# A change to a kernel

A Trainium2 kernel in raw Bass. Each change is traced through the code before it is run; then its result is given, and at the end why.

## The inputs

The reference program's inputs, by name, type and shape:

~~~text
x: float32 [128, 128, 128]
adj: float32 [128, 128, 128]
L0_gnn_epsilon: float32 []
L0_gnn_W1: float32 [128, 512]
L0_gnn_b1: float32 [512]
L0_gnn_rms_weight: float32 [512]
L0_gnn_W2: float32 [512, 128]
L0_gnn_b2: float32 [128]
L0_ffn_gate_w: float32 [128, 16]
L0_ffn_gate_b: float32 [16]
L0_ffn_w1: float32 [16, 128, 256]
L0_ffn_b1: float32 [16, 256]
L0_ffn_w2: float32 [16, 256, 128]
L0_ffn_b2: float32 [16, 128]
L0_ffn_gamma: float32 [128]
L0_ffn_beta: float32 [128]
~~~

## The kernel

This version passes the check below. Parts that the changes do not touch are left out, as marked.

~~~python
import concourse.bass as bass
from concourse import mybir
from contextlib import ExitStack
P = 128
NB = 128
GB = 4
NG = NB // GB
D = 128
H = 512
HC = H // P
E = 16
TOPK = 2
F = 256
FC = F // P
TOK = NB * P
ROW = D + 4
TILE = 256
TH = TILE // P
CAP = TOK + TILE
RING = 3
# ... lines 21 to 27 stand in the diff
SEGS = (2, 4, 6, 9, 12, 15, 18, 21, 25, FULL_AT)
NS = len(SEGS) + 2
LAG = 3
MIX_FROM = max(FIRST + 4 * min(c for c in SEGS if c > g) + E - 1 + LAG - 4 * g for g in range(FULL_AT))
MIXED = (NT - MIX_FROM) // GB
# ... lines 33 to 39 stand in the diff
LN_EPS = 1e-5
RMS_EPS = 1e-6
def gnn_moe(nc, x, adj_t, eps, w1, b1, rms_w, w2, b2, gate_w, gate_b, w_exp, w2_exp, b2_exp, gamma, beta, out):
    fp32, bf16, i32, u32 = mybir.dt.float32, mybir.dt.bfloat16, mybir.dt.int32, mybir.dt.uint32
    ALU, ACT, AX = mybir.AluOpType, mybir.ActivationFunctionType, mybir.AxisListType
    dispatched = nc.dram_tensor("dispatched", [(E + 1) * CAP, ROW], fp32, kind="Internal").ap()
    results = nc.dram_tensor("results", [NT * TILE, D], fp32, kind="Internal").ap()
# ... lines 47 to 49 left out
    with ctx:
        def sb(name, shape, dt=fp32):
            return ctx.enter_context(nc.sbuf_tensor(name, shape, dt))
# ... lines 53 to 60 left out
        before = sb("before", [P, P], bf16)
        iota_e = sb("iota_e", [P, E], i32)
        base_i = sb("base_i", [P, E], i32)
        base_e = sb("base_e", [P, E])
        iota_ti = sb("iota_ti", [P, 2], i32)
        iota_t = sb("iota_t", [P, 2])
        eps_sb = sb("eps_sb", [P, 1])
        w1_sb = sb("w1_sb", [P, H])
        w2_sb = sb("w2_sb", [P, HC, D])
        b1_sb = sb("b1_sb", [P, HC])
# ... lines 71 to 77 stand in the diff
        ln_eps4 = sb("ln_eps4", [P, 1])
        rms_eps = sb("rms_eps", [P, 1])
        gram = sb("gram", [P, D])
# ... lines 81 to 89 left out
        xs = sb("xs", [P, NB, D])
# ... lines 91 to 99 left out
        prod = sb("prod", [P, GB * P])
        rms_r = sb("rms_r", [GB, RING, P])
        rms_b = sb("rms_b", [P, RING, GB * P])
        rows = sb("rows", [P, RING, GB, TOPK, ROW])
# ... lines 104 to 113 left out
        slot_i = sb("slot_i", [P, RING, GB * TOPK], i32)
        slots = sb("slots", [P, NG, GB * TOPK])
        place = sb("place", [P, NG, GB * TOPK], i32)
        above_i = sb("above_i", [P, E], i32)
# ... lines 118 to 121 left out
        tot = sb("tot", [P, E])
        hist = sb("hist", [P, FULL_AT, GB, E], bf16)
        nt_i = sb("nt_i", [P, 2, NS, E], i32)
# ... lines 125 to 140 stand in the diff
        away = sb("away", [P, E])
        need = sb("need", [1, NS - 1], i32)
        need_f = sb("need_f", [1, 1])
        done_w = sb("done_w", [1, LAG])
        run2 = sb("run2", [P, 2, 3 * E])
        pick = sb("pick", [P, 2 * E])
        room = work[:, :, :, :].rearrange("p a b c -> p (a b c)")
# ... lines 148 to 151 left out
        table = sb("table", [1, NT + RING2, 3], i32)
        pad_row = sb("pad_row", [1, E], i32)
        pad = sb("pad", [P, TH, ROW])
        tin = sb("tin", [P, RING2, TH, ROW])
        wts = sb("wts", [P, RING2, WROW])
        w2_all = sb("w2_all", [P, FC, E * D])
        tut = sb("tut", [P, 2, TILE])
        hid = sb("hid", [P, 2, FC, TILE])
# ... lines 160 to 165 stand in the diff
        results_by_part = results.rearrange("(p a) d -> p a d", p=P)
        g3 = xn
        o3 = agg[:].rearrange("p k (j d) -> p k j d", d=D)
        bank = [ctx.enter_context(nc.psum_tensor(f"bank{k}", [P, 512], fp32)) for k in range(8)]
        h_ps, agg_ps, out_ps, q_ps, misc_ps = bank[0:4], bank[4], bank[5], bank[6], bank[7]
        tut_ps, hid_ps, exp_ps = bank[0:2], bank[2:4], bank[4:6]
# ... lines 172 to 233 left out
        b2_cut = sem("b2_cut")
# ... lines 235 to 243 left out
        padded = sem("padded")
        tin_in = ring_of("tin_in", RING2)
        wts_in = ring_of("wts_in", RING2)
# ... lines 247 to 254 left out
        t_out = sem("t_out")
        t_kept = ring_of("t_kept", RING2)
# ... lines 257 to 272 left out
        def count(i, n, per=1, each=RING):
            return per * n if i is None else i * (per * each) + per * n
        def has(i, g, n=NG):
            return i is not None or 0 <= g < n
        def pipeline(eng, step, first, lead, turns, last, each=RING):
            for t in range(first, lead):
                step(None, t)
            with eng.Fori(0, turns) as i:
                for k in range(each):
                    step(i, lead + k)
# ... lines 283 to 296 stand in the diff
                if turn < MIXED:
                    post_step(turn, (quarter,))
# ... lines 299 to 303 left out
        def pad_rows(r):
            return dispatched[bass.ds(r, TILE), :].rearrange("(p a) w -> p a w", a=TH)
        block = ctx.enter_context(nc.Block())
        @block.sync
        def _(sp):
            sp.dma_start(w1_sb[:], w1).then_inc(w1_in, 16)
            sp.dma_start(b1_sb[:], b1).then_inc(w1_in, 16)
            def step(i, t):
                g = t + 7
                if has(i, g):
                    k = g % RING
                    if g >= RING:
                        sp.wait_ge(bn_done[0], count(i, g - RING + 1))
                    b = count(i, g, GB)
                    sp.dma_start(xs[:, bass.ds(b, GB), :], x[:, bass.ds(b, GB), :]).then_inc(x_in[k], 16)
                g = t + 5
                if has(i, g):
                    k = g % RING
                    if g >= RING:
                        sp.wait_ge(agg_done, count(i, g - RING + 1))
                    sp.dma_start(adj_sb[:, k], adj_t[:, bass.ds(count(i, g, GB), GB), :]).then_inc(adj_in[k], 16)
                g = t + 1
                if has(i, g):
                    k = g % RING
                    sp.wait_ge(rb_out, count(i, g + 1))
                    sp.dma_start(r_row[k], rms_r[:, k, :]).then_inc(r_moved[k], 16)
                    sp.wait_ge(r_moved[k], count(i, g // RING + 1, 16, 1))
                    sp.dma_start(rms_b[:, k], r_row[k].rearrange("j n -> (j n)").partition_broadcast(P))\
                        .then_inc(rb_in[k], 16)
                if i is None and t == -5:
                    sp.dma_start(w2_sb[:], w2).then_inc(mid_in, 16)
                if i is None and t == 0:
                    sp.wait_ge(made2, N_MADE2)
                if has(i, t, NT * TILE // P // BLANK):
                    sp.dma_start(results_by_part[:, bass.ds(count(i, t, BLANK), BLANK), :], blank).then_inc(zeroed, 16)
            pipeline(sp, step, *P1)
            sp.wait_ge(b2_cut, 1)
            sp.dma_start(b2_split.rearrange("k (e d) -> e k d", d=D), b2e_part[:]).then_inc(b2_moved, 16)
            sp.wait_ge(b2_moved, 16)
# ... lines 343 to 381 stand in the diff
            for r in starts:
                sp.dma_start(pad_rows(r), pad[:]).then_inc(padded, 16)
            sp.wait_ge(table_done, 1)
            sp.wait_ge(kept_done, 1)
            def all_dispatched():
# ... lines 387 to 400 stand in the diff
                tile_step(None, t)
                turn, quarter = divmod(t - MIX_FROM, GB)
# ... lines 403 to 406 left out
            for k in range(RING):
                sp.wait_ge(stored[k], 16 * len(range(k, NG, RING)))
        @block.gpsimd
        def _(pool):
# ... lines 411 to 420 left out
            nc.gpsimd.memset(rows[:], 0.0).then_inc(ini2, 1)
            nc.gpsimd.memset(pad[:], 0.0).then_inc(ini2, 1)
            nc.gpsimd.memset(carry[:, 0], 0.0).then_inc(made2, 1)
            nc.gpsimd.iota(iota_e[:], pattern=[[1, E]], base=0, channel_multiplier=0).then_inc(made2, 1)
            nc.gpsimd.iota(base_i[:], pattern=[[CAP, E]], base=0, channel_multiplier=0).then_inc(made2, 1)
            nc.gpsimd.iota(above_i[:], pattern=[[CAP, E]], base=CAP, channel_multiplier=0).then_inc(made2, 1)
            nc.gpsimd.memset(tout[:], 0.0).then_inc(made2, 1)
# ... lines 428 to 431 left out
            for values, full, back in ((cap_t[:], CAP_T, (1 - E) * CAP_T), (jump[:, 1], 1, 1 - E)):
                nc.gpsimd.memset(values[:, :, 0:E - 1], float(full)).then_inc(made2, 1)
                nc.gpsimd.memset(values[:, 0:NS - 1, E - 1:E], float(back)).then_inc(made2, 1)
                nc.gpsimd.memset(values[:, NS - 1:NS, E - 1:E], float(full)).then_inc(made2, 1)
            nc.gpsimd.memset(hot[:], 0.0).then_inc(made2, 1)
            pool.wait_ge(made2, N_MADE2)
            def step(i, t):
                g = t - 3
                if has(i, g):
                    k = g % RING
                    pool.wait_ge(slot_done, count(i, g + 1))
                    pool.wait_ge(tanh_done, count(i, g + 1))
                    pool.nop(nofuse=True)
                    for n in range(GB * TOPK):
                        nc.gpsimd.indirect_dma_start(
                            dispatched, bass.IndirectOffsetOnAxis(slot_i[:, k, n:n + 1], 0),
                            rows[:, k, n // TOPK, n % TOPK, :], None).then_inc(scattered[k], 16)
# ... lines 449 to 451 left out
            _, needs = nc.values_load_multi_w_load_instructions(
                need[0:1, :], engines=[mybir.EngineType.Pool], min_val=FIRST, max_val=NT + LAG)
            for g in range(NG):
                if g == 0 or g in SEGS:
                    pool.wait_ge(t_out, needs[len([c for c in SEGS if c <= g])])
# ... lines 457 to 461 left out
                for n in range(GB * TOPK):
                    nc.gpsimd.indirect_dma_start(
                        moe_of(g)[:, n // TOPK, n % TOPK, :], None, results,
                        bass.IndirectOffsetOnAxis(place[:, g, n:n + 1], 0)).then_inc(moe_in[g % RINGM], 16)
        @block.tensor
        def _(pe):
# ... lines 468 to 482 left out
            def step(i, t):
# ... lines 484 to 572 left out
                if has(i, g):
                    pe.wait_ge(prod_done, count(i, g + 1))
                    for j in range(GB):
                        last = nc.tensor.matmul(q_ps[:, j:j + 1], prod[:, j * P:(j + 1) * P], ones_f[:],
                                                start=True, stop=True)
                    last.then_inc(ms_done, 1)
                if i is None and t == EARLY_STEP:
# ... lines 580 to 586 left out
                if has(i, g):
                    if i is None and g == 0:
# ... lines 589 to 594 left out
                if i is None and t == NG - 1:
# ... lines 596 to 600 left out
                    last.then_inc(past_done, 1)
            pipeline(pe, step, *P1[:3], NG)
# ... lines 603 to 609 stand in the diff
                if has(i, n, NT):
                    k = n % RING2
                    pe.wait_ge(tin_in[k], count(i, n // RING2 + 1, 16, 1))
                    if n >= 2:
                        pe.wait_ge(t_ut, count(i, n - 1, 1, RING2))
                    for a in range(TH):
                        last = nc.tensor.transpose(tut_ps[n % 2][:, a * P:(a + 1) * P], tin[:, k, a, 0:D],
                                                   ident[:])
                    last.then_inc(t_tr, 1)
                n = t
                if has(i, n, NT):
                    k = n % RING2
                    pe.wait_ge(wts_in[k], count(i, n // RING2 + 1, 16, 1))
                    pe.wait_ge(t_ut, count(i, n + 1, 1, RING2))
                    if n >= 2:
                        pe.wait_ge(t_relu, count(i, n - 1, 1, RING2))
                    for c in range(FC):
                        last = nc.tensor.matmul(hid_ps[n % 2][:, c * TILE:(c + 1) * TILE],
                                                wts[:, k, c * P:(c + 1) * P], tut[:, n % 2, :],
                                                start=True, stop=True)
                    last.then_inc(t_h, 1)
                n = t - 1
                if has(i, n, NT):
                    k = n % RING2
                    pe.wait_ge(t_relu, count(i, n + 1, 1, RING2))
                    if n >= 2:
                        pe.wait_ge(t_out, count(i, n - 1, 1, RING2))
                    nc.tensor.matmul(exp_ps[n % 2][:, 0:TH * D].rearrange("p (a d) -> p a d", d=D), ones_b[0:3, :],
                                     b2e[0:3, bass.ds(e, D)].unsqueeze(1).broadcast_to([3, TH, D]),
                                     start=True, stop=False)
                    for a in range(TH):
                        for c in range(FC):
                            last = nc.tensor.matmul(exp_ps[n % 2][:, a * D:(a + 1) * D],
                                                    hid[:, n % 2, c, a * P:(a + 1) * P],
                                                    w2_all[:, c, bass.ds(e, D)],
                                                    start=False, stop=(a == TH - 1 and c == FC - 1))
                    last.then_inc(t_o, 1)
            step(None, NG)
# ... lines 648 to 653 left out
            tile_step(None, -1)
            tile_step(None, 0)
            step(None, NG + 1)
            tile_step(None, 1)
            step(None, NG + 2)
            tile_step(None, 2)
            pe.wait_ge(carry_done, NG)
            pe.wait_ge(slote_done, NG)
            pe.wait_ge(ms_out, NG)
            for j in range(GB):
# ... lines 664 to 683 stand in the diff
            act.dma_start(rms_sb[:], rms_w).then_inc(eps_in, 16)
            act.dma_start(gw_sb[:], gate_w).then_inc(mid_in, 16)
            act.dma_start(b2_sb[:], b2.partition_broadcast(P)).then_inc(mid_in, 16)
            act.dma_start(gb_sb[:], gate_b.partition_broadcast(P)).then_inc(mid_in, 16)
            act.dma_start(b2e_sb[:], b2_exp).then_inc(late_in, 16)
            act.dma_start(gamma_sb[:], gamma.partition_broadcast(P)).then_inc(late_in, 16)
# ... lines 690 to 696 stand in the diff
                    nc.scalar.activation(sd[:, 0, g % RING, :], bn[:, 0, g % RING, :, 2], ACT.Sqrt,
                                         bias=ln_eps[:, 0:1], scale=1.0 / D).then_inc(sd_done[0], 1)
# ... lines 699 to 708 left out
                if i is None and 2 <= t < 2 + FC:
# ... lines 710 to 717 left out
                if has(i, g):
                    k = g % RING
                    if i is None and g == 0:
# ... lines 721 to 725 left out
                    for j in range(GB):
                        last = nc.scalar.activation(
                            rows[:, k, j, :, 0:D],
                            xs[:, bass.ds(count(i, g, GB) + j, 1), :].broadcast_to([P, TOPK, D]),
# ... lines 730 to 736 left out
                if has(i, g):
# ... lines 738 to 742 left out
                    for j in range(GB):
                        last = nc.scalar.activation(
                            xn[:, k, j, :],
# ... lines 746 to 751 stand in the diff
                    nc.scalar.activation(ut[:], misc_ps[:, :], ACT.Copy).then_inc(ut_out, 1)
                def half_gap(g):
                    act.wait_ge(gap_done, count(i, g + 1))
                    gap = rows[:, g % RING, :, :, D + 1:D + 2].rearrange("p j c o -> p (j c o)")
# ... lines 756 to 766 left out
            pipeline(act, step, *P1[:3], NG)
            def tile_step(i, t):
                n = t
                if has(i, n, NT):
                    k = n % RING2
                    if n >= 2:
                        act.wait_ge(t_o, count(i, n - 1, 1, RING2))
                    act.wait_ge(t_h, count(i, n + 1, 1, RING2))
                    for c in range(FC):
                        last = nc.scalar.activation(
                            hid[:, n % 2, c, :], hid_ps[n % 2][:, c * TILE:(c + 1) * TILE], ACT.Relu,
# ... lines 778 to 795 stand in the diff
                    if half == 0:
                        if g >= RING:
# ... lines 798 to 824 left out
        def _(dve):
            n = [0]
            def link(ins):
                n[0] += 1
                ins.then_inc(tab, 1)
                dve.wait_ge(tab, n[0])
# ... lines 831 to 849 left out
            def setup_tiles():
# ... lines 851 to 855 left out
                link(nc.vector.tensor_copy(iota_ef[:], iota_e[:]))
                link(nc.vector.tensor_copy(b2e_part[:, 0], b2e_sb[:]))
                link(nc.vector.tensor_tensor(b2e_rest[:, 0], b2e_sb[:], b2e_part[:, 0], ALU.subtract))
                link(nc.vector.tensor_copy(b2e_part[:, 1], b2e_rest[:, 0]))
                link(nc.vector.tensor_tensor(b2e_rest[:, 1], b2e_rest[:, 0], b2e_part[:, 1], ALU.subtract))
                nc.vector.tensor_copy(b2e_part[:, 2], b2e_rest[:, 1]).then_inc(b2_cut, 1)
            def tiles_of(totals, s, n, more):
                link(nc.vector.tensor_scalar(nt_i[:, 0, s:s + n, :], totals, float(more), None, ALU.add))
                link(nc.vector.tensor_single_scalar(nt_i[:, 1, s:s + n, :], nt_i[:, 0, s:s + n, :],
                                                    TILE.bit_length() - 1, op=ALU.arith_shift_right))
            def running_sum(s, n):
                for step in range(4):
                    a, b = run[:, step % 2, s:s + n, :], run[:, (step + 1) % 2, s:s + n, :]
# ... lines 869 to 883 stand in the diff
                    link(nc.vector.tensor_scalar(nt_e[:, 0, 0], early_c[:, 0], float(TILE - 1), None, ALU.add))
                    link(nc.vector.tensor_scalar(nt_e[:, 0, 1], early_c[:, 1], 0.0, None, ALU.add))
                    link(nc.vector.tensor_single_scalar(nt_e[:, 1], nt_e[:, 0], TILE.bit_length() - 1,
                                                        op=ALU.arith_shift_right))
                    link(nc.vector.tensor_copy(nt_ef[:], nt_e[:, 1]))
                if part == 1:
                    link(nc.vector.tensor_tensor(pick[:, 0:E], full, ceil, ALU.min))
                    link(nc.vector.tensor_tensor(pick[:, E:], full, pick[:, 0:E], ALU.subtract))
                    link(nc.vector.tensor_copy(run2[:, 0, E:], pick[:]))
                for step in {1: (0,), 2: (1, 2, 3, 4)}.get(part, ()):
                    a, b = run2[:, step % 2], run2[:, (step + 1) % 2]
                    link(nc.vector.tensor_tensor(b[:, E:], a[:, E:], a[:, E - (1 << step):3 * E - (1 << step)], ALU.add))
                if part == 3:
                    link(nc.vector.scalar_tensor_tensor(out=fill[:], in0=pick[:], scalar=float(FIRST),
                                                        in1=run2[:, 1, E:], op0=ALU.add, op1=ALU.subtract))
                    link(nc.vector.scalar_tensor_tensor(out=fill[:], in0=fill[:], scalar=0.0, in1=pick[:],
                                                        op0=ALU.max, op1=ALU.min))
                    link(nc.vector.tensor_tensor(upto_t[:, 1, :], fill[:, 0:E], fill[:, E:], ALU.add))
                    link(nc.vector.tensor_copy(run[:, 0, NS - 1, E // 2:], upto_t[:, 1, :]))
# ... lines 903 to 916 stand in the diff
            def tiles_by_then():
                dve.wait_ge(past_done, 1)
                past = q_ps[:, 0:FULL_AT * E].rearrange("p (s e) -> p s e", e=E)
                for first, step, n, at in ((0, 2, 3, 0), (6, 3, 5, 3), (21, 4, 2, 8)):
                    link(nc.vector.tensor_scalar(
                        nt_i[:, 0, at:at + n],
                        past[:, first:first + step * n].rearrange("p (b c) e -> p b c e", c=step)[:, :, step - 1],
                        float(TILE - 1), None, ALU.add))
# ... lines 925 to 936 stand in the diff
            def statistics(ln, i, g):
                for q in range(GB // 2):
                    last = pair_statistics(ln, g % RING, q, xs[:, bass.ds(count(i, g, GB) + 2 * q, 2), :])
# ... lines 940 to 950 left out
            def step(i, t):
                if i is None and t == -4:
                    setup_gram()
                if i is None and t == -1:
                    setup_out()
# ... lines 956 to 961 stand in the diff
                    dve.wait_ge(cleared, 3)
                g = t - 3
                if has(i, g):
                    k = g % RING
                    dve.wait_ge(lg_done, count(i, g + 1))
                    nc.vector.tensor_tensor(lgs[:], misc_ps[:, 0:GB * E].rearrange("p (j e) -> p j e", e=E),
                                            gb_sb[:, :].unsqueeze(1).broadcast_to([P, GB, E]), ALU.add)\
# ... lines 969 to 979 left out
                    nc.vector.tensor_tensor(rows[:, k, :, 0, D + 1:D + 2], top_v[:, :, 0:1], top_v[:, :, 1:2],
                                            ALU.subtract)
                    nc.vector.tensor_tensor(rows[:, k, :, 1, D + 1:D + 2], top_v[:, :, 1:2], top_v[:, :, 0:1],
                                            ALU.subtract).then_inc(gap_done, 1)
                    dve.wait_ge(topi_done, count(i, g + 1))
                    nc.vector.tensor_tensor(
                        hot[:], iota_e[:, :].unsqueeze(1).unsqueeze(1).broadcast_to([P, GB, TOPK, E]),
                        top_i[:, :, 0:TOPK].unsqueeze(3).broadcast_to([P, GB, TOPK, E]), ALU.is_equal)\
# ... lines 988 to 1071 left out
                if has(i, g):
                    dve.wait_ge(ms_done, count(i, g + 1))
                    if i is None and t == EARLY_STEP:
# ... lines 1075 to 1079 left out
                if i is None and EARLY_STEP < t < NG:
                    early_tiles(t - EARLY_STEP - 1)
            pipeline(dve, step, *P1[:3], NG)
            over = prod[:].rearrange("p (n e) -> p n e", e=E)
            of_entries = lambda a: a.unsqueeze(1).broadcast_to([P, PG * GB * TOPK, E])
            def places(i, c):
                groups = bass.ds(count(i, c, PG, 1), PG)
                own = slots[:, groups, :].rearrange("p g n -> p (g n)")
                link_p = count(i, 3 * c, 1, 3)
                nc.vector.tensor_tensor(over, own.unsqueeze(2).broadcast_to([P, PG * GB * TOPK, E]), of_entries(above[:]),
# ... lines 1090 to 1097 left out
            def totals():
                dve.wait_ge(tot_done, 1)
                link(nc.vector.tensor_copy(tot[:], misc_ps[:, 0:E]))
# ... lines 1101 to 1117 stand in the diff
                link(nc.vector.tensor_scalar(t_r[:], t_r[:], float(TILE), None, ALU.mult))
                link(nc.vector.tensor_tensor(t_n[:, 0], t_r[:].unsqueeze(2).broadcast_to([P, 2, E]),
                                             above[:].unsqueeze(1).broadcast_to([P, 2, E]), ALU.is_ge))
# ... lines 1121 to 1131 stand in the diff
                nc.vector.tensor_copy(table[:, RING2:, 2], misc_ps[0:1, 0:NT]).then_inc(kept_done, 1)
            def tile_step(i, t):
                n = t + 1
                if has(i, n, NT):
                    dve.wait_ge(t_tr, count(i, n + 1, 1, RING2))
                    if n >= 2:
                        dve.wait_ge(t_h, count(i, n - 1, 1, RING2))
                    nc.vector.tensor_copy(tut[:, n % 2, :], tut_ps[n % 2][:, 0:TILE]).then_inc(t_ut, 1)
                n = t - 1
                if has(i, n, NT):
# ... lines 1142 to 1164 stand in the diff
                    dve.wait_ge(t_kept[(n - LAG) % RING2], 16 * ((n - LAG) // RING2 + 1))
                    nc.vector.memset(done_w[:, n - NT:n - NT + 1], 0.0).then_inc(t_out, 1)
                if i is None and t in PLACES_AT:
# ... lines 1168 to 1188 stand in the diff
                    dve.wait_ge(p_sd, g + 1)
                    nc.vector.reciprocal(rs[:, 0, k], sd[:, 0, k, :]).then_inc(p_rs, 1)
# ... lines 1191 to 1205 left out
            def weigh(g):
                if 0 <= g < NG:
                    k = g % RING
                    dve.wait_ge(p_n, g + 1)
                    nc.vector.tensor_tensor(g3[:, k], n3[:, k],
                                            gamma_sb[:, :].unsqueeze(1).broadcast_to([P, GB, D]), ALU.mult)\
# ... lines 1212 to 1241 left out
def kernel(**inputs):
# ... lines 1243 to 1247 left out
    w_exp = np.concatenate([
# ... lines 1249 to 1269 left out
~~~

## The check

Each version is built for the chip and then run in the instruction-level simulator with its race detector on. The run must end, and the outputs must be finite and agree with the reference within bounds. A version can fail by a data race, a semaphore race, a deadlock, NaN or inf, wrong values, a read of memory that it has not written, or a refusal by the build. The simulator fills memory that was never written with NaN and refuses most reads of bytes that still belong to an earlier tile. The race detector takes semaphore waits and drains, with what follows from them, as order. Queue order serves between TensorE's matmuls and transposes, except in the row-tile case below; on another engine it does not order a compute instruction's write after an earlier compute instruction's read, whatever the distance. It also counts as data races, when nothing orders them, two engines on one PSUM bank and 32-partition quadrant, reads included; two matmuls from different row tiles of one tiling mode into one bank and quadrant; and two Pool instructions in which different Q7 cores both read or both write the same 16 partitions, the cores being counted from each operand's start partition. A wait on an engine's compute instruction covers its earlier compute instructions. Most reads of SBUF or PSUM bytes last written under another tensor's name are refused, padding included.

## Change 1, to the kernel above

~~~diff
--- before.py
+++ after.py
@@ -21,7 +21,8 @@
 RING2 = 6
 NT = TOK * TOPK // TILE + E - 1
 CAP_T = CAP // TILE
-FIRST = 10
+FIRST = 15
+EARLY = 2 * RING2
 EARLY_AT = 22
 EARLY_STEP = EARLY_AT + 3
 FULL_AT = 29
@@ -33,7 +34,7 @@
 RINGM = 9
 BLANK = 11
 PG = 4
-PLACES_AT = (6, 38, 52, 64, 76, 88, 100)
+PLACES_AT = (EARLY, 44, 52, 64, 76, 88, 100)
 ROOM_M = 6
 NQ = NS * E
 WROW = F + FC
@@ -71,7 +72,6 @@
         rms_sb = sb("rms_sb", [P, HC])
         b2_sb = sb("b2_sb", [P, D])
         b2e_sb = sb("b2e_sb", [E, D])
-        b2e_rest = sb("b2e_rest", [E, 2, D])
         b2e_part = sb("b2e_part", [E, 3, D], bf16)
         b2e = sb("b2e", [3, E * D], bf16)
         ln_eps = sb("ln_eps", [P, 1])
@@ -125,16 +125,17 @@
         nt_f = sb("nt_f", [P, NS - 1, E])
         upto_t = sb("upto_t", [P, NS + 1, E])
         run = sb("run", [P, 2, NS, E // 2 + E])
+        b2e_rest = run[0:E].rearrange("p q s e -> p (q s e)")[:, 0:2 * D].rearrange("p (q d) -> p q d", q=2)
         sum_t = sb("sum_t", [P, NS])
         end_t = sb("end_t", [P, NS, E])
         jump = sb("jump", [P, 2, NS, E])
         cap_t = sb("cap_t", [P, NS, E])
         fill = sb("fill", [P, 2 * E])
         iota_ef = sb("iota_ef", [P, E])
-        f_m = sb("f_m", [1, 2, RING2, E])
-        f_s = sb("f_s", [1, 2, RING2])
-        f_r = sb("f_r", [1, RING2])
-        first_table = sb("first_table", [1, RING2, 2], i32)
+        f_m = prod[0:1, 0:2 * EARLY * E].rearrange("p (q t e) -> p q t e", q=2, e=E)
+        f_s = sb("f_s", [1, 2, EARLY])
+        f_r = sb("f_r", [1, EARLY])
+        first_table = sb("first_table", [1, EARLY, 2], i32)
         early_c = sb("early_c", [P, 2, E])
         nt_e = sb("nt_e", [P, 2, 2, E], i32)
         nt_ef = sb("nt_ef", [P, 2, E])
@@ -160,6 +161,7 @@
         w1t_sb = hid[:, 0].rearrange("p c n -> p (c n)").rearrange("p (c d) -> p c d", d=D)
         gate = sb("gate", [P, 2, TH])
         tout = sb("tout", [P, RING2, TH, D])
+        tout_first = room[:, 0:RING2 * TILE].rearrange("p (k a d) -> p k a d", a=TH, d=D)
         more_room = rows[:].rearrange("p k b c w -> p (k b c w)")
         n3 = adj_sb
         blank = tout[:].rearrange("p k a d -> p (k a) d")[:, 0:BLANK]
@@ -283,14 +285,14 @@
             for t in range(lead + turns * each, last):
                 step(None, t)
         P1 = (-7, 7, (NG - 7 - 7) // RING, NG + 3)
-        P2 = (-1, 7, (NB - 2) // RING2, NT + 1)
+        P2 = (EARLY, EARLY + 1, (NT - EARLY) // RING2, NT + 1)
         def moe_of(g):
             k = g % RINGM
             part, k = (room, k) if k < ROOM_M else (more_room, k - ROOM_M)
             n = GB * TOPK * D
             return part[:, k * n:(k + 1) * n].rearrange("p (j c d) -> p j c d", j=GB, c=TOPK)
         def tiles_and_groups(eng, tile_step, post_step, tail_step):
-            pipeline(eng, tile_step, RING2, 2 * RING2 + 1, NG // RING2 - 1, MIX_FROM, RING2)
+            pipeline(eng, tile_step, EARLY, EARLY + 1, (NG - 1) // RING2, MIX_FROM, RING2)
             for t in range(MIX_FROM, NT + 1 + LAG):
                 tile_step(None, t)
                 turn, quarter = divmod(t - MIX_FROM, GB)
@@ -343,39 +345,45 @@
             sp.dma_start(b2e[:], b2_split).then_inc(b2_in, 16)
             sp.wait_ge(made2, N_MADE2)
             sp.dma_start(pad_rows(E * CAP), pad[:]).then_inc(padded, 16)
-            def tile_step(i, t, entries=table, ahead=None):
+            def places_of(entries, at, hi, lo=0):
+                _, got = nc.values_load_multi_w_load_instructions(
+                    entries[0:1, bass.ds(at, 1), lo:hi].rearrange("p t q -> p (t q)"),
+                    engines=[mybir.EngineType.SP], min_val=0, max_val=E * CAP,
+                    skip_runtime_bounds_check_because="the table holds rows of the tile list alone")
+                return got
+            def tile_load(n, row, of_w):
+                k = n % RING2
+                r = nc.s_assert_within(row, 0, E * CAP, skip_runtime_bounds_check_because="clamped in the tile list")
+                w = nc.s_assert_within(of_w, 0, (E - 1) * P,
+                                       skip_runtime_bounds_check_because="clamped in the tile list")
+                sp.dma_start(tin[:, k], dispatched[bass.ds(r, TILE), :].rearrange("(a p) w -> p a w", p=P))\
+                    .then_inc(tin_in[k], 16)
+                sp.dma_start(wts[:, k], w_exp[bass.ds(w, P), :]).then_inc(wts_in[k], 16)
+            def tile_store(n, row, of_tile):
+                d = nc.s_assert_within(row, 0, (NT - 1) * TILE,
+                                       skip_runtime_bounds_check_because="tiles lie densely there")
+                sp.dma_start(results[bass.ds(d, TILE), :].rearrange("(a p) d -> p a d", p=P), of_tile)\
+                    .then_inc(t_kept[n % RING2], 16)
+            def tile_step(i, t, ahead=None):
                 n = t + 4
-                at = count(i, n, 1, RING2)
                 loads, keeps = has(i, n, NT), has(i, n - RING2, NT)
                 if loads or keeps:
-                    k = n % RING2
-                    lo, hi = 0 if loads else 2, 3 if keeps else 2
-                    _, got = nc.values_load_multi_w_load_instructions(
-                        entries[0:1, bass.ds(at, 1), lo:hi].rearrange("p t q -> p (t q)"),
-                        engines=[mybir.EngineType.SP], min_val=0, max_val=E * CAP,
-                        skip_runtime_bounds_check_because="the table holds rows of the tile list alone")
+                    got = places_of(table, count(i, n, 1, RING2), 3 if keeps else 2, 0 if loads else 2)
                     if keeps:
                         sp.wait_ge(t_out, count(i, n - RING2 + 1, 1, RING2))
-                        d = nc.s_assert_within(got[-1], 0, (NT - 1) * TILE,
-                                               skip_runtime_bounds_check_because="tiles lie densely there")
-                        sp.dma_start(results[bass.ds(d, TILE), :].rearrange("(a p) d -> p a d", p=P), tout[:, k])\
-                            .then_inc(t_kept[k], 16)
+                        tile_store(n, got[-1], tout[:, n % RING2])
                     if ahead is not None:
                         ahead()
                     if loads:
-                        r = nc.s_assert_within(got[0], 0, E * CAP,
-                                                skip_runtime_bounds_check_because="clamped in the tile list")
-                        w = nc.s_assert_within(got[1], 0, (E - 1) * P,
-                                                skip_runtime_bounds_check_because="clamped in the tile list")
-                        sp.dma_start(tin[:, k], dispatched[bass.ds(r, TILE), :].rearrange("(a p) w -> p a w", p=P))\
-                            .then_inc(tin_in[k], 16)
-                        sp.dma_start(wts[:, k], w_exp[bass.ds(w, P), :]).then_inc(wts_in[k], 16)
+                        tile_load(n, got[0], got[1])
             sp.wait_ge(zeroed, NT * TILE // P // BLANK * 16)
             sp.wait_ge(first_done, 1)
             for k in range(RING):
                 sp.wait_ge(scattered[k], 16 * GB * TOPK * len(range(k, EARLY_AT, RING)))
-            for n in range(RING2):
-                tile_step(None, n - 4, entries=first_table)
+            for n in range(EARLY):
+                if n >= RING2:
+                    sp.wait_ge(t_out, n - RING2 + 1)
+                tile_load(n, *places_of(first_table, n, 2))
             sp.wait_ge(pad_done, 1)
             _, starts = nc.values_load_multi_w_load_instructions(
                 pad_row[0:1, 0:E // 2], engines=[mybir.EngineType.SP], min_val=0, max_val=E * CAP)
@@ -387,14 +395,17 @@
                 sp.wait_ge(padded, 16 * (E + 1))
                 for k in range(RING):
                     sp.wait_ge(scattered[k], 16 * GB * TOPK * len(range(k, NG, RING)))
-            for n in range(RING2, FIRST):
+            for n in range(EARLY, FIRST):
                 tile_step(None, n - 4)
+            for n in range(RING2):
+                sp.wait_ge(t_out, n + 1)
+                tile_store(n, places_of(table, n + RING2, 3, 2)[0], tout_first[:, n])
             tile_step(None, FIRST - 4, ahead=all_dispatched)
             def store(g):
                 if 0 <= g < NG:
                     sp.wait_ge(p_o, g + 1)
                     sp.dma_start(out[:, g * GB:(g + 1) * GB, :], o3[:, g % RING]).then_inc(stored[g % RING], 16)
-            lead = RING2 + 1
+            lead = EARLY + 1
             turns = (MIX_FROM - lead) // RING2
             pipeline(sp, tile_step, FIRST - 3, lead, turns, MIX_FROM, RING2)
             for t in range(MIX_FROM, NT + RING2 - 4):
@@ -603,7 +614,7 @@
             def tile_step(i, t):
                 n = t - 1
                 if has(i, n, NT):
-                    listed = first_table if i is None and n < RING2 else table
+                    listed = first_table if i is None and n < EARLY else table
                     e = pe.value_load(listed[0:1, bass.ds(count(i, n, 1, RING2), 1), 1], min_val=0,
                                       max_val=(E - 1) * D)
                 n = t + 1
@@ -664,20 +675,22 @@
                 last = nc.tensor.matmul(misc_ps[:, 0:E], ones_b[:], carry[:, NG % RING, j, :],
                                         start=(j == 0), stop=(j == GB - 1))
             last.then_inc(tot_done, 1)
-            tile_step(None, 3)
-            tile_step(None, 4)
+            for t in range(3, 9):
+                tile_step(None, t)
             pe.wait_ge(cols_done, 1)
             for q in range(2):
                 nc.tensor.transpose(q_ps[0:1, q * (P + E):q * (P + E) + P], t_c[:, q, 0:1], ident[:])
                 last = nc.tensor.transpose(q_ps[0:1, q * (P + E) + P:(q + 1) * (P + E)], t_c[0:E, q, 1:2],
                                            ident[0:E, 0:E])
             last.then_inc(rows_done, 1)
+            tile_step(None, 9)
             pe.wait_ge(back_done, 1)
             nc.tensor.transpose(misc_ps[0:1, 0:P], t_c[:, 2, 0:1], ident[:])
             nc.tensor.transpose(misc_ps[0:1, P:P + E], t_c[0:E, 2, 1:2], ident[0:E, 0:E]).then_inc(rows_done, 1)
-            tile_step(None, 5)
+            tile_step(None, 10)
+            tile_step(None, 11)
             pe.wait_ge(table_done, 1)
-            pipeline(pe, tile_step, RING2, P2[1], P2[2], P2[3], RING2)
+            pipeline(pe, tile_step, *P2, RING2)
         @block.scalar
         def _(act):
             act.dma_start(eps_sb[:], eps.partition_broadcast(P)).then_inc(eps_in, 16)
@@ -690,7 +703,7 @@
             act.dma_start(beta_sb[:], beta.partition_broadcast(P)).then_inc(late_in, 16)
             act.wait_ge(made, N_MADE)
             act.wait_ge(eps_in, 32)
-            def step(i, t):
+            def step(i, t, ahead_of_ut=None):
                 g = t + 3
                 if has(i, g):
                     act.wait_ge(bn_done[0], count(i, g + 1))
@@ -746,6 +759,8 @@
                             xs[:, bass.ds(count(i, g, GB) + j, 1), :].rearrange("p o d -> p (o d)"),
                             ACT.Identity, bias=nb[:, 0, k, j:j + 1], scale=rs[:, 0, k, j:j + 1])
                     last.then_inc(xn_done, 1)
+                if ahead_of_ut is not None:
+                    ahead_of_ut()
                 g = t - 2
                 if has(i, g):
                     act.wait_ge(ut_done, count(i, g + 1))
@@ -778,18 +793,19 @@
                             bias=wts[:, k, F + c:F + c + 1], scale=2.0)
                     last.then_inc(t_relu, 1)
             step(None, NG)
-            tile_step(None, 0)
-            step(None, NG + 1)
+            step(None, NG + 1, ahead_of_ut=lambda: tile_step(None, 0))
             tile_step(None, 1)
             step(None, NG + 2)
-            for t in range(2, 5):
+            for t in range(2, 7):
                 tile_step(None, t)
             act.wait_ge(pad_done, 1)
             _, starts = nc.values_load_multi_w_load_instructions(
                 pad_row[0:1, E // 2:E], engines=[mybir.EngineType.Activation], min_val=0, max_val=E * CAP)
-            for r in starts:
-                act.dma_start(pad_rows(r), pad[:]).then_inc(padded, 16)
-            tile_step(None, 5)
+            for t in range(7, 11):
+                for r in starts[2 * (t - 7):2 * (t - 6)]:
+                    act.dma_start(pad_rows(r), pad[:]).then_inc(padded, 16)
+                tile_step(None, t)
+            tile_step(None, 11)
             def normalise(g, half):
                 if 0 <= g < NG:
                     k = g % RING
@@ -869,15 +885,17 @@
                     link(nc.vector.tensor_tensor(b[:, :, E // 2:], a[:, :, E // 2:],
                                                  a[:, :, E // 2 - (1 << step):E // 2 + E - (1 << step)], ALU.add))
             flat = lambda a: a.rearrange("p s e -> p (s e)")
-            def segments(s, n):
-                link(nc.vector.tensor_tensor(run[:, 0, s:s + n, E // 2:], upto_t[:, s + 1:s + 1 + n, :],
-                                             upto_t[:, s:s + n, :], ALU.subtract))
-                running_sum(s, n)
-                link(nc.vector.tensor_tensor(end_t[:, s:s + n, :], run[:, 0, s:s + n, E // 2:],
-                                             sum_t[:, s:s + n].unsqueeze(2).broadcast_to([P, n, E]), ALU.add))
-                link(nc.vector.tensor_tensor(flat(jump[:, 0, s:s + n]), flat(upto_t[:])[:, s * E + 1:(s + n) * E + 1],
-                                             flat(upto_t[:])[:, (s + 1) * E:(s + n + 1) * E], ALU.subtract))
-                link(nc.vector.tensor_tensor(jump[:, 0, s:s + n], jump[:, 0, s:s + n], cap_t[:, s:s + n], ALU.add))
+            def segments(part):
+                if part == 0:
+                    link(nc.vector.tensor_tensor(run[:, 0, :, E // 2:], upto_t[:, 1:NS + 1, :], upto_t[:, 0:NS, :],
+                                                 ALU.subtract))
+                    running_sum(0, NS)
+                if part == 1:
+                    link(nc.vector.tensor_tensor(end_t[:], run[:, 0, :, E // 2:],
+                                                 sum_t[:].unsqueeze(2).broadcast_to([P, NS, E]), ALU.add))
+                    link(nc.vector.tensor_tensor(flat(jump[:, 0]), flat(upto_t[:])[:, 1:NS * E + 1],
+                                                 flat(upto_t[:])[:, E:(NS + 1) * E], ALU.subtract))
+                    link(nc.vector.tensor_tensor(jump[:, 0], jump[:, 0], cap_t[:], ALU.add))
             def early_tiles(part):
                 ceil, full = nt_ef[:, 0], nt_ef[:, 1]
                 if part == 0:
@@ -903,14 +921,14 @@
                 if part == 4:
                     running_sum(NS - 1, 1)
                 if part == 5:
-                    across = lambda a: a.unsqueeze(1).broadcast_to([1, RING2, E])
+                    across = lambda a: a.unsqueeze(1).broadcast_to([1, EARLY, E])
                     link(nc.vector.tensor_scalar(away[:], upto_t[:, 1, :], -1.0, float(CAP_T), ALU.mult, ALU.add))
                     link(nc.vector.tensor_tensor(f_m[:, 0], across(run[0:1, 0, NS - 1, E // 2:]),
-                                                 iota_ef[0:1, 0:RING2].unsqueeze(2).broadcast_to([1, RING2, E]),
+                                                 iota_ef[0:1, 0:EARLY].unsqueeze(2).broadcast_to([1, EARLY, E]),
                                                  ALU.is_le))
                     link(nc.vector.tensor_tensor(f_m[:, 1], f_m[:, 0], across(away[0:1, :]), ALU.mult))
                     link(nc.vector.tensor_reduce(f_s[:], f_m[:], axis=AX.X, op=ALU.add))
-                    link(nc.vector.tensor_tensor(f_r[:], f_s[:, 1, :], iota_ef[0:1, 0:RING2], ALU.add))
+                    link(nc.vector.tensor_tensor(f_r[:], f_s[:, 1, :], iota_ef[0:1, 0:EARLY], ALU.add))
                     link(nc.vector.tensor_scalar(first_table[:, :, 0], f_r[:], float(TILE), None, ALU.mult))
                     nc.vector.tensor_scalar(first_table[:, :, 1], f_s[:, 0, :], float(P), None, ALU.mult)\
                         .then_inc(first_done, 1)
@@ -925,12 +943,11 @@
                 link(nc.vector.tensor_single_scalar(nt_i[:, 1, 0:NS - 2], nt_i[:, 0, 0:NS - 2],
                                                     TILE.bit_length() - 1, op=ALU.arith_shift_right))
                 link(nc.vector.tensor_copy(nt_f[:, 0:NS - 2], nt_i[:, 1, 0:NS - 2, :]))
-            def lists_of_tiles():
+            def ends_of_lists():
                 link(nc.vector.tensor_tensor(upto_t[:, 2:NS, :], nt_f[:, 0:NS - 2, :],
                                              upto_t[:, 1:2, :].broadcast_to([P, NS - 2, E]), ALU.max))
                 link(nc.vector.tensor_reduce(sum_t[:], upto_t[:, 0:NS, :], axis=AX.X, op=ALU.add))
                 nc.vector.tensor_scalar(need[:, 0:NS - 2], sum_t[0:1, 2:NS], float(LAG), None, ALU.add).then_inc(need_done, 1)
-                segments(0, NS - 1)
             def pair_statistics(ln, k, q, rows_of_two):
                 return nc.vector.bn_stats(bn[:, ln, k, 2 * q:2 * q + 2, :].rearrange("p j s -> p (j s)"),
                                           rows_of_two.rearrange("p j d -> p d j"))
@@ -956,6 +973,7 @@
                 if i is None and t == 1:
                     setup_tiles()
                 if i is None and t == 2:
+                    dve.wait_ge(b2_cut, 1)
                     nc.vector.memset(run[:], 0.0).then_inc(cleared, 1)
                     nc.vector.memset(upto_t[:, 0, :], 0.0).then_inc(cleared, 1)
                     nc.vector.memset(run2[:], 0.0).then_inc(cleared, 1)
@@ -1101,17 +1119,19 @@
                 nc.vector.tensor_tensor(pad_row[:], base_e[0:1, :], tot[0:1, :], ALU.add).then_inc(pad_done, 1)
                 tiles_of(tot[:].unsqueeze(1), NS - 1, 1, TILE - 1)
                 link(nc.vector.tensor_copy(upto_t[:, NS, :], nt_i[:, 1, NS - 1, :]))
-                segments(NS - 1, 1)
+            def table_sums():
                 for kind in range(2):
                     for half in range(2):
                         link(nc.vector.scalar_tensor_tensor(out=t_m[:, kind, half], in0=flat(end_t[:]),
                                                             scalar=iota_t[:, half:half + 1], in1=flat(jump[:, kind]),
                                                             op0=ALU.is_le, op1=ALU.mult))
+            def table_columns():
                 link(nc.vector.tensor_reduce(t_s[:], t_m[:], axis=AX.X, op=ALU.add))
                 link(nc.vector.tensor_tensor(t_r[:], t_s[:, 0], iota_t[:], ALU.add))
                 link(nc.vector.tensor_scalar(t_c[:, 0], t_r[:], float(TILE), float(E * CAP), ALU.mult, ALU.min))
                 nc.vector.tensor_scalar(t_c[:, 1], t_s[:, 1], float(E - 1), float(P), ALU.min, ALU.mult)\
                     .then_inc(cols_done, 1)
+            def ways_back():
                 link(nc.vector.tensor_scalar(closer[:], upto_t[:, NS, :], float(-CAP_T), float(TILE), ALU.add, ALU.mult))
                 link(nc.vector.scalar_tensor_tensor(out=closer[:, E - 1:E], in0=upto_t[:, NS, 0:1], scalar=float(-TILE),
                                                     in1=closer[:, E - 1:E], op0=ALU.mult, op1=ALU.add))
@@ -1121,11 +1141,12 @@
                 link(nc.vector.tensor_tensor(t_n[:, 1], t_n[:, 0], closer[:].unsqueeze(1).broadcast_to([P, 2, E]), ALU.mult))
                 link(nc.vector.tensor_reduce(t_c[:, 2], t_n[:, 1], axis=AX.X, op=ALU.add))
                 nc.vector.tensor_tensor(t_c[:, 2], t_c[:, 2], t_r[:], ALU.add).then_inc(back_done, 1)
-            def tables():
+            def table_kept():
                 dve.wait_ge(rows_done, 1)
                 found = q_ps[0:1, 0:2 * (P + E)].rearrange("p (q t) -> p q t", q=2)
                 nc.vector.tensor_copy(table[:, 0:NT, 0:2].rearrange("p t q -> p q t"), found[:, :, 0:NT])\
                     .then_inc(table_done, 1)
+            def ways_back_kept():
                 link(nc.vector.tensor_reduce(need_f[:], upto_t[0:1, NS, :], axis=AX.X, op=ALU.add))
                 nc.vector.tensor_scalar(need[:, NS - 2:], need_f[:], float(LAG), None, ALU.add).then_inc(need_done, 1)
                 dve.wait_ge(rows_done, 2)
@@ -1142,23 +1163,24 @@
                     k = n % RING2
                     nc.vector.tensor_scalar(gate[:, n % 2], tin[:, k, :, D + 1], 0.5, 0.5, ALU.mult, ALU.add)\
                         .then_inc(t_gate, 1)
-                b = t - 7
+                b = t - EARLY - 1
                 if has(i, b, NG):
                     xb = xs[:, bass.ds(count(i, b, GB, RING2), GB), :]
                     nc.vector.tensor_tensor(xb, xb, beta_sb[:, :].unsqueeze(1).broadcast_to([P, GB, D]), ALU.add)\
                         .then_inc(beta_in, 1)
                 if has(i, n, NT):
-                    if i is None and n == RING2:
-                        for k in range(RING2 - LAG):
-                            dve.wait_ge(t_kept[k], 16)
+                    if i is None and n == EARLY:
+                        for k in range(RING2):
+                            dve.wait_ge(t_kept[k], 16 * len(range(k, EARLY - LAG, RING2)))
                         k = n % RING2
-                    if n >= RING2:
+                    if i is not None or n >= EARLY:
                         dve.wait_ge(t_kept[(n - LAG) % RING2], count(i, (n - LAG) // RING2 + 1, 16, 1))
                     dve.wait_ge(t_o, count(i, n + 1, 1, RING2))
                     dve.wait_ge(t_gate, count(i, n + 1, 1, RING2))
+                    into = tout_first if i is None and n < RING2 else tout
                     for a in range(TH):
                         last = nc.vector.scalar_tensor_tensor(
-                            out=tout[:, k, a, :], in0=exp_ps[n % 2][:, a * D:(a + 1) * D],
+                            out=into[:, k, a, :], in0=exp_ps[n % 2][:, a * D:(a + 1) * D],
                             scalar=gate[:, n % 2, a:a + 1], in1=tin[:, k, a, 0:D], op0=ALU.mult, op1=ALU.add)
                     last.then_inc(t_out, 1)
                 elif i is None and NT <= n < NT + LAG:
@@ -1168,21 +1190,33 @@
                     places(None, 1 + PLACES_AT.index(t))
             step(None, NG)
             tile_step(None, -1)
+            tile_step(None, 0)
             step(None, NG + 1)
-            tile_step(None, 0)
-            tiles_by_then()
             tile_step(None, 1)
             step(None, NG + 2)
             tile_step(None, 2)
-            lists_of_tiles()
+            tiles_by_then()
             tile_step(None, 3)
             totals()
-            tables()
+            tile_step(None, 4)
+            ends_of_lists()
+            tile_step(None, 5)
+            segments(0)
+            tile_step(None, 6)
+            segments(1)
+            table_sums()
+            tile_step(None, 7)
+            table_columns()
+            tile_step(None, 8)
+            ways_back()
+            tile_step(None, 9)
+            table_kept()
+            tile_step(None, 10)
+            ways_back_kept()
             dve.wait_ge(u_done, NG)
             dve.wait_ge(slots_done, NG)
-            tile_step(None, 4)
             places(None, 0)
-            tile_step(None, 5)
+            tile_step(None, 11)
             def scale(g):
                 if 0 <= g < NG:
                     k = g % RING
~~~

### Trace

1. The hunks in order.
- Constants: `FIRST` 10→15, `EARLY = 12`. `PLACES_AT` starts (12, 44, ...).
- `b2e_rest` becomes a view of `run`; `f_m` a view of `prod`; `f_s`, `f_r`, `first_table` grow to 12 entries.
- `tout_first` is a view of `room`, columns 0..1535.
- `P2` becomes (12, 13, 21, 144); `tiles_and_groups` starts at 12 with lead 13 and 5 turns.
- SP: 12 early loads; tiles 0..5 stored from `tout_first`; `t_kept` is shared by these.
- PE: tiles 3..11 spread around the table transposes.
- ACT: `tile_step(None, 0)` moves inside `step(NG+1)`; pads are interleaved with tiles 7..10.
- DVE: `segments` and the tables are cut into parts; a `b2_cut` wait precedes the memset of `run`; `t_kept` waits and the `into` choice change; order of the tail changes.

2. `b2e_rest`: `run` has 2·12·24 = 576 columns, and the view takes 256, on partitions 0..15. Its last reader is the copy that increments `b2_cut`. The new `dve.wait_ge(b2_cut, 1)` stands before `memset(run[:])`. The write after read is ordered, and the name stays `run`. Closed.

3. `f_m`: 2·12·16 = 384 of 512 columns of `prod`. Part 5 of `early_tiles` runs at t = 25+1+5 = 31, below `NG` = 32. By that step the DVE has waited `ms_done`, whose matmuls read `prod`. Both halves of `f_m` are written before the reduce, each by a `link`. The lines of `step` that write `prod` are left out, so which engine writes it there is not settled; nothing printed shows a conflict.

4. Does the new order deadlock? SP load n ≥ 6 waits `t_out` ≥ n-5, so PE tile t (transposing n = t+1) needs DVE tile t-4. DVE tile t needs PE tile t (`t_tr`, `t_o`), and PE tile t needs DVE tile t-1 (`t_ut`).
- DVE `totals` needs `tot_done`, which PE issues after tile 2.
- PE waits `cols_done` after tile 8; the DVE gives it after its tile 7, which needs only PE tile 7.
- PE tile 9 follows `rows_done` 1; DVE `ways_back` comes before DVE tile 9, so `back_done` arrives without PE tile 10.
- `table_kept` precedes tile 10, and PE waits `table_done` after tile 11.
- ACT tile 0 inside `step(NG+1)` waits `t_h` 1, from PE tile 0, issued ahead of PE `step(NG+1)`.
- SP then waits `pad_done`, `table_done`, `kept_done`; none of them needs a load past n = 11 (DVE `ways_back_kept` sits after tile 10).
No cycle.

5. `q_ps` holds `past` until `tiles_by_then`, now after tile 2. PE's next printed write there is after `cols_done`, which comes later on the DVE. Closed on the printed lines.

6. `tout_first`: 6·2·128 = 1536 columns. DVE writes tile 0 in `tile_step(None, 1)`, after `t_o` 1, which PE issues behind its `step(NG+1)`. Lines 148 to 151 are left out, so an overlap with a view of `room` there cannot be tested.

7. Who stores the first tiles? SP order: `tile_step` for n = 12, 13, 14 stores tiles 6, 7, 8 from `tout[:, 0..2]` on `t_kept[0..2]`. Then tiles 0..5 go from `tout_first` on `t_kept[0..5]`; then n = 15 stores tile 9 on `t_kept[3]`. Table column 2 is shifted by `RING2`, so entry n+6 holds tile n's place. Indices agree.

8. Who guards the reuse of `tout[:, 0]` by tile 12? Tile 6 wrote it, and SP's DMA reads it. The intended guard is `if i is None and n == EARLY:`, with 32 for k = 0, 1, 2 and 16 for the others. Here n = t-1, so n = 12 means t = 13.
- The tail runs `pipeline(eng, tile_step, EARLY, EARLY + 1, (NG - 1) // RING2, MIX_FROM, RING2)`.
- The static part is `range(12, 13)`: t = 12 only, n = 11.
- t = 13..18 is the body of `Fori`, called as `step(i, lead + k)`, so i is not None there.
- Static calls resume at t = 43, n = 42.
The condition therefore never holds, and no such wait is emitted. Before the change the static part was t = 6..12, which included t = 7, n = 6, so the old block was live.

9. Does the other wait cover it? `if i is not None or n >= EARLY` gives, for n = 12 on the first trip, `t_kept[3]` ≥ 32: the stores of tiles 3 and 9. n = 13 gives `t_kept[4]` ≥ 32, n = 14 gives `t_kept[5]` ≥ 32. `t_kept[0]` is first waited at n = 15, for 48. So tiles 12, 13 and 14 are written to `tout[:, 0]`, `[1]`, `[2]` with no wait on the stores of tiles 6, 7, 8.

10. Does some other chain imply that those stores ended? `t_o` 13 rests on load 12, issued after store 6 with no wait for its end. Tile 9's store is issued later on the same SP queue, but the Trainium skill's DMA page says completion is not FIFO per issuing engine and that the full count of a DMA's own semaphore shows it has landed. SP's `all_dispatched` waits only `padded` and `scattered`. No printed wait on `t_kept[0..2]` stands before n = 12..14, so the DVE write and the DMA read are unordered.

11. Semaphore race? With the block absent, `t_kept[3]` is waited at 32, the sum of tiles 3 and 9, and `t_kept[0]` at 48, the sum of 0, 6 and 12. Tile 15's store needs `t_out` 16 and tile 18's needs 19, both after those waits. No wait meets a partial mix.

12. Gather: `need` is at least `FIRST + LAG` = 18, so `t_out` 18 implies n = 17 passed, where `t_kept[2]` ≥ 48 was taken. Tiles 0..8 are stored by then, so Pool's reads and its writes to `room` are ordered after them.

13. `PLACES_AT`: the loop ends at t = 43 and `MIX_FROM` = 15+16+15+3 = 49. 12 and 44 are both static, so all eight `places` calls occur. Closed.

14. Weighing: deadlock, semaphores and view sizes close on the printed lines. The one finding is the dead guard: tiles 12 to 14 overwrite `tout[:, 0..2]` while the stores of tiles 6 to 8 may still be reading. It needs no particular timing for the race detector to see. The forecast is a data race on `tout`.

Verdict before the run: it fails with a data race (chance of passing: 8 in 100).

### Result

The version passed the check. It also gave the right result on a Trainium2 chip.

## Why change 1 passed

A near version deadlocked:

~~~text
DeadlockException: Deadlock detected!
simulate(): machine quiescent with 10 timeline(s) still parked — deadlock:
  Core 0: DVE waits for an instruction of its own.
  The program has branches, so an instruction said to be still to come may never run.
  Core 0: DVE is stuck at I-10534 (TensorTensor, kernel.py:1110): over_done (Sem221) is 7 and must be >= 10. DVE I-10534 (TensorTensor, kernel.py:1110) would add 1, but DVE is stuck at it; 13 more instructions would add to it.
[cut]
~~~

From that version to this one:

~~~diff
--- before.py
+++ after.py
@@ -35,5 +35,5 @@
 BLANK = 11
 PG = 4
-PLACES_AT = (EARLY, 38, 52, 64, 76, 88, 100)
+PLACES_AT = (EARLY, 44, 52, 64, 76, 88, 100)
 ROOM_M = 6
 NQ = NS * E
~~~

The easiest break is the schedule of `places`. `pipeline(eng, tile_step, EARLY, EARLY + 1, (NG - 1) // RING2, MIX_FROM, RING2)` calls t = 12 statically, t = 13 to 42 inside the hardware loop and t = 43 to 48 statically again. `if i is None and t in PLACES_AT:` fires only in static calls.

The near version listed 38, inside the loop, so call c = 2 was never emitted. Calls 0 and 1 gave `over_done` 6, the first instruction of call 3 made it 7, and the next waited for 3·3 + 1 = 10. Calls 3 to 7 hold 15 increments: one done, one stuck, and the message's 13 more. With 44 all seven entries are static and the eight calls run in order. The rule comes from the code and the message.

The guard `if i is None and n == EARLY:` is indeed never emitted. Tile 12 still waits `t_kept[3]` at 32, which needs the store of tile 9, issued on SP after that of tile 6. Both stores spread over 128 partitions, so all 16 engines. The Trainium skill's DMA page makes each increment land after every earlier write of its engine, which covers tile 6. The checker likely follows the same rule; no message shows this.

The trace in hindsight. Step 10 went wrong. It took "completion is not FIFO per issuing engine" as the end of the matter and concluded "the DVE write and the DMA read are unordered". The Trainium skill's example there is a later DMA on one engine behind an earlier one on 16. The same passage says the increment lands only after every earlier write from that SDMA engine. The printed `results[bass.ds(d, TILE), :].rearrange("(a p) d -> p a d", p=P)` gives every store a leading dimension of 128, hence 16 engines, so the full count for tile 9 includes the end of tile 6's store. That comparison of shapes was not made.

Step 14's claim that the race detector would see it regardless of timing falls with it.

Step 8 is right that the block is dead, and steps 9 and 11 count the waits correctly. Step 13 closed the place where the near version failed.

To carry over. When a change moves trips from static calls into a hardware loop, check each `i is None` condition against the trips still static. Before calling a lost DMA wait a race, check whether a later DMA on the same queue, spread over all the same engines, is waited for in full.
